# A change to a kernel

A Trainium2 kernel in raw Bass. Each change is traced through the code before it is run; then its result is given, and at the end why.

## The inputs

From the reference program:

~~~python
kernel_name = 'mk_vit_tower_postln_d1_tok_img768_r4_0e045a'
~~~

The reference program's inputs, by name, type and shape:

~~~text
x: float32 [64, 3, 224, 224]
L0_tok_W: float32 [192, 768]
L0_attn_log_slope: float32 [12]
L0_attn_Wq: float32 [192, 192]
L0_attn_Wk: float32 [192, 192]
L0_attn_Wv: float32 [192, 192]
L0_attn_Wo: float32 [192, 192]
L0_attn_Wg1: float32 [192, 16]
L0_attn_Wg2: float32 [16, 192]
L0_attn_ln_w: float32 [192]
L0_attn_ln_b: float32 [192]
L0_ffn_slots: float32 [64, 192]
L0_ffn_scale: float32 [64]
L0_ffn_fc1_weight: float32 [64, 192, 768]
L0_ffn_fc1_bias: float32 [64, 768]
L0_ffn_fc2_weight: float32 [64, 768, 192]
L0_ffn_fc2_bias: float32 [64, 192]
L0_ffn_norm_weight: float32 [192]
~~~

## The kernel

This version passes the check below. Parts that the changes do not touch are left out, as marked.

~~~python
from contextlib import ExitStack
import concourse.bass as bass
from concourse import mybir
F32 = mybir.dt.float32
F32R = mybir.dt.float32r
ALU = mybir.AluOpType
ACT = mybir.ActivationFunctionType
AX = mybir.AxisListType.X
NB, C_IN, IMG, PATCH = 64, 3, 224, 16
GRID = IMG // PATCH
TOK = GRID * GRID
T = TOK // 2
PT = 2 * TOK
NP = NB // 2
D = 192
KP = PATCH * PATCH * C_IN // 128
G = D // 2
H = 12
HD = D // H
HA = 8
HB = H - HA
DA, DB = HA * HD, HB * HD
COLS = PT + TOK
HX = HA + 2 * HB
RANK = 16
ZL, ZT = 32, 64
ZK = ZT + RANK
GZ = ZL + RANK
S = 64
F = 768
FH = F // 2
FJ = F // 128
NU = S // 2
RING = 6
TURNS, REST = NU // RING, NU % RING
assert RING % 2 == 0 and REST % 2 == 0
DEEP = 4
REGION = 34048
EARLY = 4
STAGE_AT = 4 * 24832
SLOT = 3 * F + 2 * FJ * D
U_SOON = 27
PARTS = ((0, 2 * DEEP), (2 * DEEP, NP))
Y2 = 3
assert RING % Y2 == 0
BANK = 512
EPS = 1e-5
assert 2 * DB == DA == 128
SC_AT = 2
K_AT, Q_AT, V_AT = (2, 0), (3, 1), (4, 5)
LG_AT = 2 * D
def vit_tower(nc, xT, W, Wq, Wk, Wv, Wo, Wg1, Wg2, log_slope, row_slope, ln_w, ln_b, slots, scale, fc1, fc1b, fc2, fc2b,
              norm_w, out):
    h2_dram = nc.dram_tensor("h2_dram", [NP, T, 4, D], F32, kind="Internal").ap()
    comb_dram = nc.dram_tensor("comb_dram", [NP, 128, TOK], F32, kind="Internal").ap()
    y2_dram = nc.dram_tensor("y2_dram", [S, 2, NP, D], F32, kind="Internal").ap()
    y2_rows = y2_dram.rearrange("(u s) a p d -> u (s a p) d", s=2)
    out_v = out.rearrange("b t d -> (b t) d").rearrange("(p x m) d -> p m x d", x=4, m=T)
    with ExitStack() as ctx:
        def sb(name, shape):
            return ctx.enter_context(nc.sbuf_tensor(name, shape, F32))
        def sb_r(name, shape):
            return ctx.enter_context(nc.sbuf_tensor(name, shape, F32R))
        def sem(name):
            return ctx.enter_context(nc.semaphore(name))
        ps = ctx.enter_context(nc.psum_tensor("ps", [128, 8, BANK], F32))
# ... lines 67 to 74 left out
        def placer(at):
            at = [at]
            def place(name, shape, dtype=F32):
                size = 4
                for n in shape[1:]:
                    size *= n
                t = nc.alloc_sbuf_tensor_at(name, shape, dtype, offset=at[0])
                at[0] += -(-size // 32) * 32
                assert at[0] <= region_at + 4 * fence.shape[1], (name, at[0] - region_at)
                return t
            return place
# ... lines 86 to 154 left out
        DT = sb("DT", [T, 2, 128])
        Lt, Lc, Ec, Cn = (sb(n, [T, 4, S]) for n in ("Lt", "Lc", "Ec", "Cn"))
# ... lines 157 to 192 left out
        nra_rdy, nrm_rdy, invn_rdy, cosc_rdy = (sem(n) for n in ("nra_rdy", "nrm_rdy", "invn_rdy", "cosc_rdy"))
        h2_stored = sem("h2_stored")
        tokT_mm, tokT_sb = sem("tokT_mm"), sem("tokT_sb")
        lg_mm, Lt_rdy, lneg_rdy = sem("lg_mm"), sem("Lt_rdy"), sem("lneg_rdy")
        Es_rdy, lrec_rdy = sem("Es_rdy"), sem("lrec_rdy")
        lt_mm, cmx_rdy, Lc_rdy, Ec_rdy = (sem(n) for n in ("lt_mm", "cmx_rdy", "Lc_rdy", "Ec_rdy"))
        csum_rdy, crec_rdy, Cn_rdy = sem("csum_rdy"), sem("crec_rdy"), sem("Cn_rdy")
        dt_mm, DT_sb = sem("dt_mm"), sem("DT_sb")
        y_mm, y_sb, yT_mm, yT_sb = sem("y_mm"), sem("y_sb"), sem("yT_mm"), sem("yT_sb")
        cb_mm, cb_sb, comb_stored = sem("cb_mm"), sem("cb_sb"), sem("comb_stored")
        w_loaded = [sem(f"w_loaded{n}") for n in range(RING)]
        pick_rdy, fc1_mm, gelu_rdy = sem("pick_rdy"), sem("fc1_mm"), sem("gelu_rdy")
# ... lines 205 to 213 left out
        def phase1(eng, step):
            step(0, False, False, False, False, True)
            step(1, True, False, False, False, True)
            step(2, True, True, False, False, True)
            step(3, True, True, True, False, True)
            with eng.Fori(4, NP - 1) as i:
                step(i, True, True, True, True, True)
            step(NP - 1, True, True, True, True, False)
        def phase2(eng, step):
            for n in range(RING):
                step(n, n, 0)
            with eng.Fori(1, TURNS) as v:
                for n in range(RING):
                    step(RING * v + n, n, v)
            for n in range(REST):
                step(RING * TURNS + n, n, TURNS)
        def phase3(eng, step):
            for n in range(DEEP):
                step(n, n, 0)
            with eng.Fori(1, NP // DEEP) as w:
                for n in range(DEEP):
                    step(DEEP * w + n, n, w)
        def at_start(w):
            return isinstance(w, int) and w == 0
        block = ctx.enter_context(nc.Block())
        @block.sync
        def _(sp):
# ... lines 241 to 258 left out
            def load_weights(u, n):
                sp.dma_start(w1v[n][:, :, :], fc1[u]).then_inc(w_loaded[n], 16)
                sp.dma_start(w2v[n][:, :, :, :], fc2[u]).then_inc(w_loaded[n], 16)
            def store_h2(j):
                sp.wait_ge(h2_rdy, 4 * j + 4)
                sp.dma_start(h2_dram[j], h2[:, :, :]).then_inc(h2_stored, 16)
            def store_comb(j):
                sp.wait_ge(cb_sb, j + 1)
                sp.dma_start(comb_dram[j], cst[:, :]).then_inc(comb_stored, 16)
            def load_x(i):
                sp.wait_ge(xl_rdy, KP * i)
                sp.dma_start(x_sb[:, :, :], xT[i]).then_inc(x_loaded, 16)
# ... lines 271 to 274 left out
            def step(i, d, e):
                if d:
                    store_h2(i - 2)
                load_x(i + 2)
                if e:
                    store_comb(i - 3)
# ... lines 281 to 284 left out
            step(1, False, False)
            step(2, True, False)
            with sp.Fori(3, NP - 2) as i:
                step(i, True, True)
            store_h2(NP - 4)
            store_comb(NP - 5)
# ... lines 291 to 306 left out
            def load_comb(p, n):
                sp.dma_start(cbuf[:, n], comb_dram[p]).then_inc(cbuf_loaded[n], 16)
            def load_h2(p, n):
                sp.dma_start(h2r[:, n], h2_dram[p]).then_inc(h2r_loaded[n], 16)
# ... lines 311 to 315 left out
            def slot_step(u, n):
                sp.wait_ge(fc2_mm, u + 1)
                load_weights(u + RING, n)
# ... lines 319 to 323 left out
            def load_y2(u0, u1, p0, p1, there):
                for a in range(2):
                    rows = slice(64 * a + 2 * u0, 64 * a + 2 * u1)
                    sp.dma_start(y2r[rows, p0:p1, :], y2_dram[2 * u0:2 * u1, a, p0:p1, :]).then_inc(there, 16)
# ... lines 328 to 346 left out
        def _(pool):
            pool.iota(dist[:, :], [[1, T]], base=0, channel_multiplier=-1,
                      allow_small_or_imprecise_dtypes=True).then_inc(dist_st, 1)
            pool.wait_ge(dist_st, 1)
            pool.iota(steps[:, :], [[1, T]], base=0, channel_multiplier=0,
                      allow_small_or_imprecise_dtypes=True).then_inc(dist_st, 1)
            pool.wait_ge(dist_st, 2)
            pool.iota(left[:, :], [[0, 1]], base=T, channel_multiplier=-1,
                      allow_small_or_imprecise_dtypes=True).then_inc(dist_st, 1)
            pool.wait_ge(ident_st, 1)
            pool.affine_select(out=ident[:, :], in_=ident[:, :], compare_op=ALU.not_equal, fill=1.0, base=0,
# ... lines 358 to 366 left out
            def split_x(i, chunks):
                for k in chunks:
                    pool.wait_ge(xh_rdy, 2 * i + k // (KP // 2) + 1)
                    pool.tensor_tensor(xl[:, k], x_sb[:, k], xh[:, k].bitcast(F32), ALU.subtract)\
                        .then_inc(xl_rdy, 1)
# ... lines 372 to 375 left out
            def causal_decays():
                pool.wait_ge(dec_exp, HX)
                pool.affine_select(out=dec[:, :, :], in_=dec[:, :, :], compare_op=ALU.is_ge, fill=0.0, base=0,
                                   pattern=[[0, HX], [1, T]], channel_multiplier=-1).then_inc(dec_rdy, 1)
            pool.wait_ge(expo_st, 4)
            def slot_norms():
                pool.wait_ge(sl_st, 1)
                pool.tensor_tensor(slst[:, 1:2], slst[:, 0:1], expo[0:S, 1, 0:1], ALU.pow).then_inc(sl_st, 1)
                pool.wait_ge(sl_st, 2)
                pool.tensor_scalar(slst[:, 1:2], slst[:, 1:2], EPS, None, ALU.max).then_inc(sl_st, 1)
            def step(i, c, d, e, f, more):
# ... lines 387 to 416 left out
                if d:
                    combine_weights(i - 2)
            def low_h(i, k):
                pool.wait_ge(hTh_rdy, 2 * i + k + 1)
                pool.tensor_tensor(hTl[:, k], hT[:, k], hTh[:, k].bitcast(F32), ALU.subtract).then_inc(hTl_rdy[k], 1)
            def inverse_norms(j):
                pool.wait_ge(nrm_rdy, j + 1)
                pool.tensor_tensor(invn[:, :], nrm[:, :], expo[0:T, 0], ALU.pow).then_inc(invn_rdy, 1)
            def first_norm(j, x):
                c = slice(x, 4, 2)
                pool.wait_ge(mv1_rdy, 4 * j + 2 * x + 2)
                pool.tensor_tensor(ve1[:, c], mv1[:, c, 1], expo[0:T, 3, c], ALU.add).then_inc(ve1_rdy, 1)
                pool.wait_ge(ve1_rdy, 2 * j + x + 1)
                pool.tensor_tensor(rstd1[:, c], ve1[:, c], expo[0:T, 0, c], ALU.pow).then_inc(rstd1_rdy, 1)
            def token_scales(j):
                pool.wait_ge(mv2_rdy, 4 * j + 4)
                pool.tensor_tensor(ve2[:, 0], mv2[:, :, 1], expo[0:T, 3], ALU.add).then_inc(ve2_rdy, 1)
                pool.tensor_scalar(ve2[:, 1], mv2[:, :, 1], 1.0 + EPS, EPS * EPS, ALU.mult, ALU.add)\
                    .then_inc(ve2_rdy, 1)
                pool.wait_ge(ve2_rdy, 2 * j + 2)
                if not (isinstance(j, int) and j == 0):
                    pool.wait_ge(cosc_rdy, j)
                pool.tensor_tensor(ra[:, :, :], ve2[:, :, :], expo[0:T, 0].unsqueeze(1).to_broadcast([T, 2, 4]),
                                   ALU.pow).then_inc(ra_rdy, 1)
            def scaled_tokens(j):
                pool.wait_ge(ra_rdy, j + 1)
                pool.wait_ge(gn_rdy, 4 * j + 4)
                if not (isinstance(j, int) and j == 0):
                    pool.wait_ge(y_mm, j)
                for t in range(4):
                    pool.tensor_tensor(xn[0:T, t], gn[0:T, t], amp[:, t:t + 1].to_broadcast([T, D]), ALU.mult)\
                        .then_inc(xn_rdy, 1)
            def combine_weights(j):
                pool.wait_ge(crec_rdy, j + 1)
                if not (isinstance(j, int) and j == 0):
                    pool.wait_ge(cb_mm, j)
                pool.tensor_tensor(Cn[:, :, :], Ec[:, :, :], crec[:, :].unsqueeze(2).to_broadcast([T, 4, S]),
                                   ALU.mult).then_inc(Cn_rdy, 1)
            phase1(pool, step)
            one, last = NP - 2, NP - 1
            first_norm(last, 0)
            inverse_norms(one)
            first_norm(last, 1)
            scaled_tokens(one)
            token_scales(last)
            combine_weights(one)
            inverse_norms(last)
            scaled_tokens(last)
            combine_weights(last)
            pool.wait_ge(bias1_rdy, 2)
            pool.wait_ge(pick_sum, 1)
            def slot_step(u, n, v):
                if not (isinstance(u, int) and u < 2):
                    pool.wait_ge(fc1_mm, u - 1)
                src = pick[:, :].rearrange("p (u s) -> p u s", s=2)
                pool.tensor_copy(pickb[:, n % 2, 0:2], src[:, u].unsqueeze(2).to_broadcast([128, 2, NB]))\
                    .then_inc(pick_rdy, 1)
                pool.tensor_copy(pickb[:, n % 2, 2:3], src[:, u, 0:1].unsqueeze(2).to_broadcast([128, 1, NB]))\
                    .then_inc(pick_rdy, 1)
            phase2(pool, slot_step)
            def out_rstd(p, n):
                pool.wait_ge(mv3_rdy, 4 * p + 4)
                pool.tensor_tensor(ve[0:T, n], mv3[:, n, :, 1], expo[0:T, 3], ALU.add).then_inc(ve4_rdy, 1)
                pool.wait_ge(ve4_rdy, p + 1)
                pool.tensor_tensor(rstd3[:, n], ve[0:T, n], expo[0:T, 0], ALU.pow).then_inc(rstd3_rdy, 1)
            def bias(p, n):
                pool.tensor_tensor(y2b[:, n], y2r[:, p], b2[:, :], ALU.add).then_inc(y2b_rdy, 1)
            pool.wait_ge(y2r_soon, 32 * NP // (2 * DEEP))
            pool.wait_ge(y2r_loaded[0], 32)
# ... lines 486 to 498 left out
        def _(act):
            act.wait_ge(slopes_loaded, 32)
            act.wait_ge(dist_st, 4)
            def decays(heads):
                for h in heads:
                    c = h if h < HA else HA + h
                    act.activation(dec[:, h, :], dist[:, :], ACT.Exp, scale=slope[:, c:c + 1]).then_inc(dec_exp, 1)
            def round_x(i, k):
                act.wait_ge(x_loaded, 16 * i + 16)
                c = slice(k * KP // 2, (k + 1) * KP // 2)
                act.activation(xh[:, c], x_sb[:, c], ACT.Copy).then_inc(xh_rdy, 1)
# ... lines 510 to 512 left out
            decays(range(H, HX))
            act.activation(kdec[:, :], slope[:, :], ACT.Exp, scale=left[:, 0:1]).then_inc(tables, 1)
            for g in range(2):
                act.activation(qdec[:, g], steps[:, :], ACT.Exp, scale=rslope[:, g:g + 1]).then_inc(tables, 1)
            act.wait_ge(parity_rdy, 2)
            act.wait_ge(zeroed, 2)
            def use_table(func):
                act.activation(warm[:, 1:2], warm[:, 0:1], func)
            def step(i, c, d, e, f, more):
# ... lines 522 to 525 left out
                if d:
                    second_norm(i - 2)
                turned_h(i)
                if d:
                    squares(i - 2)
                if d:
                    act.wait_ge(tokT_mm, i - 1)
                    act.activation(tokT[:, :, :], ps[0:G, 6:8, 0:PT], ACT.Copy).then_inc(tokT_sb, 1)
                act.wait_ge(hT_mm, 2 * i + 2)
                act.activation(kA[0:64, :], ps[64:128, 1, 0:PT], ACT.Copy).then_inc(hlo_sb, 1)
                use_table(ACT.Silu)
                act.wait_ge(hx_rdy, 2 * i + 2)
                act.activation(hTh[:, 1], hT[:, 1], ACT.Copy).then_inc(hTh_rdy, 1)
# ... lines 539 to 559 left out
                last.then_inc(q_sb, 1)
                if e:
                    combine_kept(i - 3, 0, f)
                if more:
                    round_x(i + 1, 1)
                if c:
                    act.wait_ge(og_sb, 2 * i)
                act.wait_ge(g_mm, 2 * i + 1)
                act.activation(gt[:, 0:PT], ps[:, 0, 0:PT], ACT.Tanh, scale=0.5).then_inc(g_sb, 1)
                act.wait_ge(g_mm, 2 * i + 2)
                for a in range(2):
                    last = act.activation(gt[DB * a:DB * a + DB, PT:COLS], ps[0:DB, 1, a * TOK:(a + 1) * TOK],
                                          ACT.Tanh, scale=0.5)
                last.then_inc(g_sb, 1)
                if d:
                    use_table(ACT.Exp)
                    slot_exponentials(i - 2)
                    if e:
                        slot_inputs_kept(i - 3, 1, 0)
                    dispatch(i - 2)
                    token_exponentials(i - 2)
            def turned_v(i, a):
                act.wait_ge(v_mm, 2 * i + a + 1)
                dst = vpad[:, 2 * a:2 * a + 2].rearrange("p t (j q d) -> p (t j) q d", q=4, d=HD)
                src = ps[0:T, V_AT[a], 0:2 * D].rearrange("p (j q d) -> p j q d", q=2, d=HD)
                act.activation(dst[:, :, 0:4:3, :], src, ACT.Silu).then_inc(v_sb, 1)
            def squares(j):
                for t in range(4):
                    act.wait_ge(gn_rdy, 4 * j + t + 1)
                    act.activation(ysq[:, t], gn[0:T, t], ACT.Square, accum_out=ss[:, t:t + 1]).then_inc(ss_rdy, 1)
            def second_norm(j):
                act.wait_ge(mur_rdy, j + 1)
                if not (isinstance(j, int) and j == 0):
                    act.wait_ge(h2_stored, 16 * j)
                for t in range(4):
                    act.activation(h2[0:T, t], t2[0:T, t], ACT.Identity, scale=ra[:, 0, t:t + 1],
                                   bias=mur[:, t:t + 1]).then_inc(h2_rdy, 1)
            def turned_h(i):
                act.wait_ge(hT_mm, 2 * i + 1)
                act.activation(hT[:, 0], ps[:, 0, 0:PT], ACT.Copy).then_inc(hT_sb, 1)
                act.wait_ge(hT_sb, i + 1)
                act.activation(hTh[:, 0], hT[:, 0], ACT.Copy).then_inc(hTh_rdy, 1)
            def slot_exponentials(j):
                act.wait_ge(lneg_rdy, j + 1)
                act.activation(Es[:, :], ps[:, 0, 0:TOK], ACT.Exp, bias=lneg[:, 0:1],
                               accum_out=lsum[:, 0:1]).then_inc(Es_rdy, 1)
            def token_exponentials(j):
                act.wait_ge(Lc_rdy, j + 1)
                act.activation(Ec[:, :, :], Lc[:, :, :], ACT.Exp).then_inc(Ec_rdy, 1)
            def dispatch(j):
                act.wait_ge(dt_mm, j + 1)
                act.activation(DT[:, :, :], ps[0:T, 0, 0:256].rearrange("p (c s) -> p c s", c=2),
                               ACT.Copy).then_inc(DT_sb, 1)
                act.wait_ge(lrec_rdy, j + 1)
                act.wait_ge(y_mm, j + 1)
                act.activation(ysb[:, :], ps[:, 1, 0:D], ACT.Identity, scale=lrec[:, 0:1]).then_inc(y_sb, 1)
            def combine_kept(j, bank, again):
                if again:
                    act.wait_ge(comb_stored, 16 * j)
                act.wait_ge(cb_mm, j + 1)
                act.activation(cst[:, :], ps[:, bank, 0:TOK], ACT.Copy).then_inc(cb_sb, 1)
            def slot_inputs_kept(j, bank, at):
                act.wait_ge(yT_mm, j + 1)
                for dst, c in ((yT0, slice(at, at + 2 * S)), (yT1, slice(at + 2 * S, at + 3 * S))):
                    act.activation(dst[:, :, :].rearrange("x s (a p) -> x a s p", a=2)[:, :, :, j],
                                   ps[:, bank, c].rearrange("x (a s) -> x a s", a=2), ACT.Copy).then_inc(yT_sb, 1)
            phase1(act, step)
            def token_rows(j):
                act.wait_ge(tokT_mm, j + 1)
                act.activation(tokT[:, :, :], ps[0:G, 6:8, 0:PT], ACT.Copy).then_inc(tokT_sb, 1)
            one, last = NP - 2, NP - 1
            for g, n in enumerate((slice(0, PT), slice(PT, COLS))):
                act.wait_ge(og_sb, 2 * last + 1 + g)
                act.activation(ogh[:, n], og[:, n], ACT.Copy).then_inc(ogh_rdy, 1)
            second_norm(one)
            squares(one)
            token_rows(one)
            slot_inputs_kept(one - 1, 0, TOK)
            combine_kept(one - 1, 0, True)
            use_table(ACT.Exp)
            slot_exponentials(one)
            dispatch(one)
            slot_inputs_kept(one, 5, 0)
            token_exponentials(one)
            squares(last)
            token_rows(last)
            second_norm(last)
            combine_kept(one, 4, True)
            slot_exponentials(last)
            dispatch(last)
            token_exponentials(last)
            slot_inputs_kept(last, 5, 0)
            combine_kept(last, 4, True)
            def slot_step(u, n, v):
                act.wait_ge(fc1_mm, u + 1)
                act.activation(hg[:, :].rearrange("p (x f) -> p x f", x=2), ps[:, 0:2, 0:FH], ACT.Gelu)\
                    .then_inc(gelu_rdy, 1)
                if not (isinstance(u, int) and u == 0):
                    store_y2(u - 1, (n - 1) % Y2)
            def store_y2(u, m):
                act.wait_ge(y2st_rdy, u + 1)
                act.dma_start(y2_rows[u], y2st[:, m, :]).then_inc(y2_stored[m], 16)
            phase2(act, slot_step)
            store_y2(NU - 1, (NU - 1) % Y2)
            def out_step(p, n, w):
                act.wait_ge(nb3_rdy, p + 1)
                act.wait_ge(rstd3_rdy, p + 1)
                if not at_start(w):
                    act.wait_ge(out_stored[n], 16 * w)
                for t in range(4):
                    act.activation(o_sb[:, n, t], res[:, n, t], ACT.Identity,
                                   bias=nb3[:, n, t:t + 1], scale=rstd3[:, n, t:t + 1]).then_inc(o_rdy, 1)
                act.wait_ge(o_rdy, 4 * p + 4)
                act.dma_start(out_v[p], o_sb[:, n]).then_inc(out_stored[n], 16)
            phase3(act, out_step)
        @block.vector
        def _(dve):
# ... lines 677 to 708 left out
            def value_weights():
                dve.wait_ge(v_loaded, 64)
                dve.tensor_copy(wvh[:, :, :], wvst[:, :, :]).then_inc(w_split, 1)
                dve.tensor_copy(gw[:, :], gst[:, :]).then_inc(w_split, 1)
                dve.wait_ge(w_split, 10)
                dve.tensor_tensor(wvl[:, :, :], wvst[:, :, :], wvh[:, :, :].bitcast(F32), ALU.subtract)\
                    .then_inc(w_split, 1)
                low = slice(ZL, GZ)
                dve.tensor_tensor(gw[low, :], gst[low, :], gw[low, :].bitcast(F32), ALU.subtract).then_inc(w_split, 1)
            def output_weights():
                dve.tensor_scalar(woh[:, :, :], wo[:, :, :], 0.5, None, ALU.mult).then_inc(wo_halved, 1)
                dve.wait_ge(wo_halved, 1)
                dve.scalar_tensor_tensor(wol[:, :, :], wo[:, :, :], 0.5, woh[:, :, :].bitcast(F32),
                                         ALU.mult, ALU.subtract).then_inc(wo_halved, 1)
            def slot_rows():
                dve.tensor_tensor_reduce(out=slq[:, :], in0=sl[:, :], in1=sl[:, :], scale=1.0, scalar=0.0,
                                         op0=ALU.mult, op1=ALU.add, accum_out=slst[:, 0:1]).then_inc(sl_st, 1)
                dve.tensor_copy(bias1[:, :], bst[:, :]).then_inc(bias1_rdy, 1)
                dve.wait_ge(bias1_rdy, 1)
                dve.tensor_tensor(bias1[S:128, :], bst[S:128, :], bias1[S:128, :].bitcast(F32), ALU.subtract)\
                    .then_inc(bias1_rdy, 1)
                dve.wait_ge(sl_st, 3)
                dve.reciprocal(slst[:, 2:3], slst[:, 1:2]).then_inc(sl_st, 1)
                dve.wait_ge(sl_st, 4)
                dve.tensor_scalar(slq[:, :], sl[:, :], slst[:, 2:3], slst[:, 3:4], ALU.mult, ALU.mult)\
                    .then_inc(sl_st, 1)
            def slots_kept():
                dve.wait_ge(slT_mm, 1)
                dve.tensor_copy(slT[:, :, :], ps[0:G, 5, 0:2 * S].rearrange("p (k s) -> p k s", k=2))\
                    .then_inc(slT_sb, 1)
            def tiles(x):
                return (x, 2 + x)
            def product_of(t):
                return ps[0:T, SC_AT + 2 * (t % 2) + t // 2, 0:D]
            def statistics(j, x):
                dve.wait_ge(wo_mm, 2 * j + x + 1)
                for t in tiles(x):
                    dve.bn_stats(st1[:, t, :], product_of(t))
            def first_norm(j, x):
                statistics(j, x)
                dve.drain()
                for t in tiles(x):
                    dve.bn_aggr(mv1[:, t, :], st1[:, t, :]).then_inc(mv1_rdy, 1)
                dve.wait_ge(mv1_rdy, 4 * j + 2 * x + 2)
                if x == 0 and not (isinstance(j, int) and j == 0):
                    dve.wait_ge(h2_rdy, 4 * j)
                for t in tiles(x):
                    dve.scalar_tensor_tensor(t2[0:T, t], product_of(t), mv1[:, t, 0:1], lnw[:, :],
                                             ALU.subtract, ALU.mult).then_inc(t1_rdy, 1)
            def residual(j, x):
                dve.wait_ge(rstd1_rdy, 2 * j + x + 1)
                for a, t in enumerate(tiles(x)):
                    dve.wait_ge(t1_rdy, 4 * j + 2 * x + a + 1)
                    dve.scalar_tensor_tensor(t2[0:T, t], t2[0:T, t], rstd1[:, t:t + 1], hb[0:T, t],
                                             ALU.mult, ALU.add).then_inc(t2_rdy, 1)
            def residual_statistics(j, x):
                for a, t in enumerate(tiles(x)):
                    dve.wait_ge(t2_rdy, 4 * j + 2 * x + a + 1)
                    dve.bn_stats(st2[:, t, :], t2[0:T, t])
                dve.drain()
                for t in tiles(x):
                    dve.bn_aggr(mv2[:, t, :], st2[:, t, :]).then_inc(mv2_rdy, 1)
            def tokens(j):
                dve.wait_ge(mv2_rdy, 4 * j + 4)
                if not (isinstance(j, int) and j == 0):
                    dve.wait_ge(xn_rdy, 4 * j)
                    dve.wait_ge(tokT_mm, j)
                    dve.wait_ge(ss_rdy, 4 * j)
                for t in range(4):
                    dve.scalar_tensor_tensor(gn[0:T, t], t2[0:T, t], mv2[:, t, 0:1], nw[:, :],
                                             ALU.subtract, ALU.mult).then_inc(gn_rdy, 1)
            def token_norms(j):
                dve.wait_ge(ss_rdy, 4 * j + 4)
                dve.wait_ge(ra_rdy, j + 1)
                dve.tensor_tensor(nra[:, :], ss[:, :], amp, ALU.mult).then_inc(nra_rdy, 1)
                dve.wait_ge(nra_rdy, j + 1)
                dve.tensor_tensor(nrb[:, :], nra[:, :], amp, ALU.mult).then_inc(nrb_rdy, 1)
                dve.wait_ge(nrb_rdy, j + 1)
                dve.tensor_scalar(nrm[:, :], nrb[:, :], EPS * EPS, None, ALU.max).then_inc(nrm_rdy, 1)
            def mean_shifts(j):
                dve.wait_ge(ra_rdy, j + 1)
                dve.scalar_tensor_tensor(mur[:, :], mv2[:, :, 0], -1.0, rstd2, ALU.mult, ALU.mult).then_inc(mur_rdy, 1)
            def cosine_scales(j):
                dve.wait_ge(invn_rdy, j + 1)
                dve.tensor_tensor(cosc[:, :], amp, invn[:, :], ALU.mult).then_inc(cosc_rdy, 1)
            def summed_h(i):
                dve.wait_ge(hlo_sb, i + 1)
                for x in range(2):
                    dve.tensor_tensor(hT[64 * x:64 * x + 64, 1], ps[0:64, 1, 0:PT], kA[0:64, :],
                                      ALU.add)                        .then_inc(hx_rdy, 1)
            def decay(i, k):
                if k == 2:
                    dve.wait_ge(val_mm, 3 * i + 1)
                dve.wait_ge(sc_mm, 3 * i + k + 1)
                src = ps[0:T, SC_AT:SC_AT + 4, 0:PT].rearrange("p r (c n) -> p r c n", c=2)
                dst = p_sb[:, k % 2].rearrange("p c (r n) -> p r c n", r=4)
                heads = dec[:, 0:HA] if k < 2 else dec[:, HA:HX]
                rate = heads.rearrange("p (r b) n -> p r (b n)", b=2)
                dve.tensor_tensor(dst, src, rate.unsqueeze(2).to_broadcast([T, 4, 2, TOK]), ALU.mult)\
                    .then_inc(p_rdy, 1)
            def gated(i, g):
                c = slice(0, PT) if g == 0 else slice(PT, COLS)
                dve.wait_ge(pv_mm, 2 * i + g + 1)
                dve.wait_ge(g_sb, 2 * i + g + 1)
                dve.scalar_tensor_tensor(og[:, c], gt[:, c], 1.0, ps[:, 6 + g, 0:(PT, TOK)[g]],
                                         ALU.add, ALU.mult).then_inc(og_sb, 1)
            def cosines(j):
                dve.wait_ge(lg_mm, j + 1)
                dve.wait_ge(cosc_rdy, j + 1)
                lg = ps[0:T, 6:8, LG_AT:LG_AT + 2 * S].rearrange("p x (t s) -> p x t s", s=S)
                dve.tensor_tensor(Lt[:, :, :].rearrange("p (t x) s -> p x t s", x=2), lg,
                                  cosc[:, :].rearrange("p (x t) -> p x t", x=2).unsqueeze(3)
                                  .to_broadcast([T, 2, 2, S]), ALU.mult).then_inc(Lt_rdy, 1)
            def shifted_logits(j):
                dve.wait_ge(Lt_rdy, j + 1)
                dve.reduce_max(cmx[:, :], Lt[:, :, :], AX).then_inc(cmx_rdy, 1)
                dve.wait_ge(cmx_rdy, j + 1)
                dve.tensor_tensor(Lc[:, :, :], Lt[:, :, :], cmx[:, :].unsqueeze(2).to_broadcast([T, 4, S]),
                                  ALU.subtract).then_inc(Lc_rdy, 1)
            def slot_maxima(j):
                dve.wait_ge(lt_mm, j + 1)
                dve.reduce_max(lneg[:, :], ps[:, 0, 0:TOK], AX, negate=True).then_inc(lneg_rdy, 1)
            def slot_sums(j):
                dve.wait_ge(Es_rdy, j + 1)
                dve.reciprocal(lrec[:, :], lsum[:, :]).then_inc(lrec_rdy, 1)
            def token_sums(j):
                dve.wait_ge(Ec_rdy, j + 1)
                dve.reduce_sum(csum[:, :], Ec[:, :, :], AX).then_inc(csum_rdy, 1)
                dve.wait_ge(csum_rdy, j + 1)
                dve.reciprocal(crec[:, :], csum[:, :]).then_inc(crec_rdy, 1)
            def step(i, c, d, e, f, more):
                if d:
                    mean_shifts(i - 2)
                if c:
                    for g, n in enumerate((slice(0, PT), slice(PT, COLS))):
# ... lines 844 to 860 left out
                if d:
                    token_norms(i - 2)
                if c:
                    residual(i - 1, 1)
                    residual_statistics(i - 1, 1)
                if d:
                    cosine_scales(i - 2)
                dve.wait_ge(zh_rdy, i + 1)
                dve.tensor_tensor(zs[ZT:ZK, :], ps[DB:DB + RANK, Q_AT[1], 0:PT], zs[0:RANK, :].bitcast(F32),
# ... lines 870 to 888 left out
                if d:
                    cosines(i - 2)
                decay(i, 1)
                if d:
# ... lines 893 to 910 left out
                    token_sums(i - 2)
            phase1(dve, step)
            one, last = NP - 2, NP - 1
            mean_shifts(one)
            for g, n in enumerate((slice(0, PT), slice(PT, COLS))):
                dve.wait_ge(ogh_rdy, 2 * last + 1 + g)
                dve.tensor_tensor(ogl[:, n], og[:, n], ogh[:, n].bitcast(F32), ALU.subtract).then_inc(ogl_rdy, 1)
            tokens(one)
            first_norm(last, 0)
            token_norms(one)
            first_norm(last, 1)
            residual(last, 0)
            cosine_scales(one)
            cosines(one)
            residual(last, 1)
            residual_statistics(last, 0)
            residual_statistics(last, 1)
            slot_maxima(one)
            tokens(last)
            slot_sums(one)
            shifted_logits(one)
            token_norms(last)
            mean_shifts(last)
            token_sums(one)
            cosine_scales(last)
            cosines(last)
            slot_maxima(last)
            shifted_logits(last)
            slot_sums(last)
            token_sums(last)
            def slot_step(u, n, v):
                m = n % Y2
                dve.wait_ge(tr_mm, u + 1)
                dve.tensor_copy(hgT[:, :, :].rearrange("p (x j) b -> p x (j b)", x=2), ps[:, 2:4, 0:FH])\
                    .then_inc(hgT_rdy, 1)
                if not (isinstance(u, int) and u < Y2):
                    dve.wait_ge(y2_stored[m], 16 * (RING // Y2 * v + n // Y2))
                dve.wait_ge(fc2_mm, u + 1)
                dve.tensor_copy(y2st[:, m], ps[:, 4 + n % 2, 0:D]).then_inc(y2st_rdy, 1)
            phase2(dve, slot_step)
            def out_step(p, n, w):
                dve.wait_ge(cmb_mm, p + 1)
                dve.wait_ge(h2r_loaded[n], 16 * w + 16)
                if not at_start(w):
                    dve.wait_ge(o_rdy, 4 * (p + 1 - DEEP))
                dve.tensor_tensor(res[0:T, n].rearrange("p (x t) d -> p x (t d)", x=2),
                                  ps[0:T, 2 * n:2 * n + 2, 0:2 * D],
                                  h2r[:, n].rearrange("p (x t) d -> p x (t d)", x=2), ALU.add)\
                    .then_inc(res_rdy, 1)
                dve.wait_ge(res_rdy, p + 1)
                for t in range(4):
# ... lines 962 to 967 left out
            def shift(p, n):
                dve.wait_ge(rstd3_rdy, p + 1)
                dve.scalar_tensor_tensor(nb3[:, n], mv3[:, n, :, 0], -1.0, rstd3[:, n],
                                         ALU.mult, ALU.mult).then_inc(nb3_rdy, 1)
# ... lines 972 to 974 left out
        def _(pe):
            pe.wait_ge(ident_st, 2)
            def idle_products(bank, count):
                for _ in range(count):
                    pe.matmul(ps[:, bank, 0:128], ident[:, :], ident[:, :], start=True, stop=True)
            def product(out, hi, lo, x_hi, x_lo, start, stop):
                pe.matmul(out, hi, x_lo, start=start, stop=False)
                pe.matmul(out, lo, x_hi, start=False, stop=False)
                return pe.matmul(out, hi, x_hi, start=False, stop=stop)
            KEYS = (K_AT, wkh, wkl, (slice(0, DA), slice(DA, D)), k_mm)
            QUERIES = (Q_AT, wqh, wql, (slice(0, DA), slice(DA, D + GZ)), q_mm)
            def projected(i):
                pe.wait_ge(hTl_rdy[0], i + 1)
                for banks, hi, lo, groups, done in (KEYS, QUERIES):
                    for bank, m in zip(banks, groups):
                        if bank == Q_AT[1]:
                            pe.wait_ge(hx_rdy, 2 * i + 2)
                        product(ps[0:m.stop - m.start, bank, 0:PT], hi[:, 0, m], lo[:, 0, m], hTh[:, 0], hTl[:, 0],
                                True, False)
                h_turned(i, 1)
                pe.wait_ge(hTl_rdy[1], i + 1)
# ... lines 996 to 1004 left out
            def rows_of_v(i, a):
                for t in (2 * a, 2 * a + 1):
                    for k in range(2):
                        n = slice(t * T, (t + 1) * T)
                        mm = product(ps[0:T, V_AT[a], (t % 2) * D:(t % 2) * D + D],
                                     hTh[:, k, n], hTl[:, k, n], wvh[:, k], wvl[:, k], k == 0, k == 1)
                mm.then_inc(v_mm, 1)
            def gate(i):
                pe.wait_ge(q_sb, 2 * i + 2)
                pe.wait_ge(zl_rdy, i + 1)
                pe.matmul(ps[:, 0, 0:PT], gw[:, 0:DA], zs[:, :], start=True, stop=True).then_inc(g_mm, 1)
                pe.matmul(ps[0:DB, 1, 0:PT], gw[:, DA:D], zs[:, :], start=True, stop=True).then_inc(g_mm, 1)
            def slots_turned():
                pe.wait_ge(ident_st, 2)
                pe.wait_ge(sl_st, 5)
                for k in range(2):
                    mm = pe.transpose(ps[0:G, 5, k * S:(k + 1) * S], slq[:, k * G:(k + 1) * G], ident[0:S, 0:S])
                mm.then_inc(slT_mm, 1)
            def project_out(j, x):
# ... lines 1024 to 1026 left out
                for a in range(2):
                    n = slice((2 * a + x) * T, (2 * a + x + 1) * T)
                    product(ps[0:T, SC_AT + 2 * x + a, 0:D], ogh[:, n], ogl[:, n], woh[:, 0], wol[:, 0], True, False)
                n = slice(PT + x * T, PT + (x + 1) * T)
                for o, w in ((ogh, wol), (ogl, woh), (ogh, woh)):
# ... lines 1032 to 1052 left out
            def scores(i, k, c):
# ... lines 1054 to 1059 left out
                for mt in range(2):
                    n = slice(k * TOK + mt * T, k * TOK + mt * T + T) if k < 2 else slice(mt * T, mt * T + T)
                    for r in range(4):
                        rows = slice(32 * r, 32 * r + 32)
                        keys, queries = (kA, qA) if k < 2 else (kB, qB)
                        mm = pe.matmul(ps[0:T, SC_AT + r, mt * TOK:(mt + 1) * TOK].rearrange("p (b n) -> p b n", b=2),
                                       keys[rows, n], queries[rows, :, n], start=True, stop=True)
                mm.then_inc(sc_mm, 1)
            def keys_turned(i):
                pe.wait_ge(k_sb, 2 * i + 2)
                for a in range(2):
                    pe.transpose(ps[0:T, 6, a * DA:(a + 1) * DA], kA[:, a * TOK:a * TOK + T], ident[:, :])
                pe.transpose(ps[0:T, 6, 2 * DA:2 * D], kB[:, 0:T], ident[:, :]).then_inc(kt_mm, 1)
            def states(i):
                pe.wait_ge(kts_rdy, i + 1)
                for x in range(3):
                    for r in range(4):
                        a, pair = (x, r) if x < 2 else (r // 2, HA // 2 + r % 2)
                        v = vpad[:, 2 * a].rearrange("p (j q d) -> p j q d", q=4, d=HD)
                        mm = pe.matmul(ps[32 * r:32 * r + 32, 7, 2 * HD * x:2 * HD * x + 2 * HD]
                                       .rearrange("p (q d) -> p q d", q=2),
                                       kts[:, x * DA + 32 * r:x * DA + 32 * r + 32], v[:, pair, 0:4:3, :],
                                       start=True, stop=True)
                mm.then_inc(s_mm, 1)
            def values(i, k):
# ... lines 1085 to 1099 left out
            def carried_ready(i):
                pe.wait_ge(s_sb, i + 1)
                pe.wait_ge(qd_rdy, 2 * i + 2)
            def carried(i, g):
                for x in ((0, 1), (2,))[g]:
                    for r in range(4):
                        rows, at = slice(32 * r, 32 * r + 32), (x * TOK if x < 2 else 0) + T
                        mm = pe.matmul(ps[rows, 6 + g, at:at + T], state[rows, x], qd[rows, x],
                                       start=False, stop=(x > 0))
                mm.then_inc(pv_mm, 1)
            def slot_inputs_turned(j, bank, at):
                pe.wait_ge(y_sb, j + 1)
                pe.transpose(ps[:, bank, at:at + 2 * S], ysb[:, 0:128], ident[:, :])
                for odd in range(2):
                    mm = pe.matmul(ps[64 * odd:64 * odd + 64, bank, at + 2 * S:at + 3 * S], ysb[:, 128:D],
                                   ident[:, odd:128:2], start=True, stop=True)
                mm.then_inc(yT_mm, 1)
            def combine_turned(j, bank):
                pe.wait_ge(Cn_rdy, j + 1)
                for k in range(2):
                    mm = pe.transpose(ps[:, bank, k * T:(k + 1) * T], Cn[:, 2 * k:2 * k + 2, :], ident[0:T, 0:T])
                mm.then_inc(cb_mm, 1)
            def token_features(j):
                pe.wait_ge(gn_rdy, 4 * j + 4)
                for t in range(4):
                    for k in range(2):
                        mm = pe.transpose(ps[0:G, 6 + k, t * T:(t + 1) * T], gn[0:T, t, k * G:(k + 1) * G],
                                          ident[0:T, 0:T])
                mm.then_inc(tokT_mm, 1)
            def logits(j):
                pe.wait_ge(tokT_sb, j + 1)
                for t in range(4):
                    at = LG_AT + S * (t % 2)
                    for k in range(2):
                        mm = pe.matmul(ps[0:T, 6 + t // 2, at:at + S], tokT[0:G, k, t * T:(t + 1) * T], slT[:, k, :],
                                       start=(k == 0), stop=(k == 1))
                mm.then_inc(lg_mm, 1)
            def logits_turned(j):
                pe.wait_ge(Lt_rdy, j + 1)
                for k in range(2):
                    mm = pe.transpose(ps[:, 0, k * T:(k + 1) * T], Lt[0:T, 2 * k:2 * k + 2, :], ident[0:T, 0:T])
                mm.then_inc(lt_mm, 1)
            def dispatch_turned(j):
                pe.wait_ge(Es_rdy, j + 1)
                for k in range(2):
                    mm = pe.transpose(ps[0:T, 0, 128 * k:128 * k + 128], Es[:, k * T:(k + 1) * T], ident[:, :])
                mm.then_inc(dt_mm, 1)
            def slot_inputs(j):
                pe.wait_ge(xn_rdy, 4 * j + 4)
                pe.wait_ge(DT_sb, j + 1)
                for k in range(2):
                    for a in range(2):
                        mm = pe.matmul(ps[64 * a:64 * a + 64, 1, 0:D], DT[:, k, 64 * a:64 * a + 64],
                                       xn[0:T, 2 * a + k], start=(k == 0), stop=(k == 1))
                mm.then_inc(y_mm, 1)
            def h_turned(i, k):
# ... lines 1156 to 1161 left out
                else:
                    pe.wait_ge(hx_rdy, 2 * i + 2)
                    for mt in range(2):
                        for a in range(2):
                            rows, at, n = slice(64 * a, 64 * a + 64), mt * D + 128, (2 * a + mt) * T
                            mm = pe.matmul(ps[0:T, 6 + a, at:at + 64], hT[rows, 1, n:n + T],
                                           ident[rows, rows], start=True, stop=True)
            def step(i, c, d, e, f, more):
                embed(i, 0, c, e)
# ... lines 1171 to 1198 left out
                if e:
                    combine_turned(i - 3, 0)
                scores(i, 1, c)
                if e:
                    pe.wait_ge(cb_sb, i - 2)
                gate(i)
                if d:
# ... lines 1206 to 1208 left out
                if d:
                    pe.wait_ge(g_sb, 2 * i + 1)
                    logits_turned(i - 2)
                scores(i, 2, c)
                carried_ready(i)
# ... lines 1214 to 1226 left out
                carried(i, 1)
            def drain():
                one, last = NP - 2, NP - 1
                idle_products(0, 8)
                project_out(last, 0)
                token_features(one)
                project_out(last, 1)
                combine_turned(one - 1, 0)
                slot_inputs_turned(one - 1, 0, TOK)
                logits(one)
                idle_products(1, 6)
                pe.wait_ge(cb_sb, one)
                pe.wait_ge(yT_sb, 2 * one)
                logits_turned(one)
                idle_products(1, 8)
                dispatch_turned(one)
                idle_products(1, 2)
                slot_inputs(one)
                pe.wait_ge(t1_rdy, 4 * NP)
                slot_inputs_turned(one, 5, 0)
                idle_products(2, 8)
                token_features(last)
                idle_products(2, 4)
                logits(last)
                combine_turned(one, 4)
                idle_products(2, 2)
                logits_turned(last)
                idle_products(2, 6)
                dispatch_turned(last)
                idle_products(2, 2)
                slot_inputs(last)
                pe.wait_ge(yT_sb, 2 * last)
                slot_inputs_turned(last, 5, 0)
                pe.wait_ge(cb_sb, last)
                combine_turned(last, 4)
            idle_products(7, 18)
            pe.wait_ge(w_split, 4)
            phase1(pe, step)
            drain()
            pe.wait_ge(cb_sb, NP)
            pe.wait_ge(yT_sb, 2 * NP)
            def half_of(s, x):
                return s if x == 0 else 1 - s
            def fc2_pair(u, n):
                pe.wait_ge(hgT_rdy, u + 1)
                if not (isinstance(u, int) and u < 2):
                    pe.wait_ge(y2st_rdy, u - 1)
                for k in range(FJ):
                    for s in range(2):
                        at = 64 * half_of(s, k // 3)
                        mm = pe.matmul(ps[64 * s:64 * s + 64, 4 + n % 2, 0:D], hgT[:, k, at:at + 64],
                                       w2v[n][:, s, k], start=(k == 0), stop=(k == FJ - 1))
                mm.then_inc(fc2_mm, 1)
            def slot_step(u, n, v):
                start = isinstance(u, int) and u == 0
                pe.wait_ge(w_loaded[n], 32 * v + 32)
                pe.wait_ge(pick_rdy, 2 * u + 2)
                if not start:
                    pe.wait_ge(gelu_rdy, u)
                y_u = yT0[:, :, :].rearrange("p (u s) b -> p u s b", s=2)
                for x in range(2):
                    f = slice(x * FH, (x + 1) * FH)
                    pe.matmul(ps[:, x, 0:FH], pickb[:, n % 2, x:x + 2].rearrange("p s b -> p (s b)"), bias1[:, f],
                              start=True, stop=False)
                for x in range(2):
                    f = slice(x * FH, (x + 1) * FH)
                    for s in range(2):
                        at = 64 * half_of(s, x)
                        pe.matmul(ps[at:at + 64, x, 0:FH], y_u[:, u, s], w1v[n][:, s, f], start=False, stop=False)
                for x in range(2):
                    f = slice(x * FH, (x + 1) * FH)
                    for s in range(2):
                        at, half = 64 * half_of(s, x), slice(64 * s, 64 * s + 64)
                        mm = pe.matmul(ps[at:at + 64, x, 0:FH], yT1[half, u], w1v[n][half, 2, f],
                                       start=False, stop=True)
                mm.then_inc(fc1_mm, 1)
                if not start:
                    fc2_pair(u - 1, (n - 1) % RING)
                pe.wait_ge(gelu_rdy, u + 1)
                if not start:
                    pe.wait_ge(hgT_rdy, u)
                for k in range(FJ):
                    mm = pe.transpose(ps[:, 2 + k // 3, (k % 3) * 128:(k % 3) * 128 + 128],
                                      hg[:, 128 * k:128 * k + 128], ident[:, :])
                mm.then_inc(tr_mm, 1)
            for u in range(NU):
                slot_step(u, u % RING, u // RING)
            fc2_pair(NU - 1, (NU - 1) % RING)
            pe.wait_ge(hgT_rdy, NU)
            def out_step(p, n, w):
                pe.wait_ge(cbuf_loaded[n], 16 * w + 16)
                pe.wait_ge(y2b_rdy, p + 1)
                if not at_start(w):
                    pe.wait_ge(res_rdy, p + 1 - DEEP)
                for t in range(4):
                    a, k = t // 2, t % 2
                    mm = pe.matmul(ps[0:T, 2 * n + a, k * D:(k + 1) * D],
                                   cbuf[64 * a:64 * a + 64, n, k * T:(k + 1) * T],
                                   y2b[64 * a:64 * a + 64, n, :], start=True, stop=True)
                mm.then_inc(cmb_mm, 1)
            phase3(pe, out_step)
N_LOADS = 10
def kernel(**inputs):
# ... lines 1330 to 1334 left out
    def rows(w):
        return np.stack([w[0:128], np.concatenate([w[128:D], w[128:D]])], axis=1)
    slope = g["L0_attn_log_slope"]
    arrays = {
# ... lines 1339 to 1347 left out
        "row_slope": np.stack([np.repeat(slope[0:HA], HD), np.tile(np.repeat(slope[HA:H], HD), 2)], axis=1),
# ... lines 1349 to 1363 left out
    for name, a in arrays.items():
        feed[f"in_{name}"] = np.ascontiguousarray(a)
        aps.append(nc.dram_tensor(f"in_{name}", list(a.shape), F32, kind="ExternalInput").ap())
    out = nc.dram_tensor("out", [NB, TOK, D], F32, kind="ExternalOutput").ap()
# ... lines 1368 to 1371 left out
~~~

## The check

Each version is built for the chip and then run in the instruction-level simulator with its race detector on. The run must end, and the outputs must be finite and agree with the reference within bounds. A version can fail by a data race, a semaphore race, a deadlock, NaN or inf, wrong values, a read of memory that it has not written, or a refusal by the build. The simulator fills memory that was never written with NaN and refuses most reads of bytes that still belong to an earlier tile.

## Change 1, to the kernel above

~~~diff
--- before.py
+++ after.py
@@ -459,9 +459,9 @@
             first_norm(last, 1)
             scaled_tokens(one)
             token_scales(last)
-            combine_weights(one)
             inverse_norms(last)
             scaled_tokens(last)
+            combine_weights(one)
             combine_weights(last)
             pool.wait_ge(bias1_rdy, 2)
             pool.wait_ge(pick_sum, 1)
@@ -577,6 +577,7 @@
                     if e:
                         slot_inputs_kept(i - 3, 1, 0)
                     dispatch(i - 2)
+                    slot_inputs_scaled(i - 2)
                     token_exponentials(i - 2)
             def turned_v(i, a):
                 act.wait_ge(v_mm, 2 * i + a + 1)
@@ -610,6 +611,7 @@
                 act.wait_ge(dt_mm, j + 1)
                 act.activation(DT[:, :, :], ps[0:T, 0, 0:256].rearrange("p (c s) -> p c s", c=2),
                                ACT.Copy).then_inc(DT_sb, 1)
+            def slot_inputs_scaled(j):
                 act.wait_ge(lrec_rdy, j + 1)
                 act.wait_ge(y_mm, j + 1)
                 act.activation(ysb[:, :], ps[:, 1, 0:D], ACT.Identity, scale=lrec[:, 0:1]).then_inc(y_sb, 1)
@@ -636,20 +638,21 @@
             token_rows(one)
             slot_inputs_kept(one - 1, 0, TOK)
             combine_kept(one - 1, 0, True)
-            use_table(ACT.Exp)
             slot_exponentials(one)
             dispatch(one)
+            squares(last)
+            slot_inputs_scaled(one)
+            token_rows(last)
             slot_inputs_kept(one, 5, 0)
             token_exponentials(one)
-            squares(last)
-            token_rows(last)
-            second_norm(last)
             combine_kept(one, 4, True)
             slot_exponentials(last)
             dispatch(last)
+            slot_inputs_scaled(last)
             token_exponentials(last)
             slot_inputs_kept(last, 5, 0)
-            combine_kept(last, 4, True)
+            second_norm(last)
+            combine_kept(last, 6, True)
             def slot_step(u, n, v):
                 act.wait_ge(fc1_mm, u + 1)
                 act.activation(hg[:, :].rearrange("p (x f) -> p x f", x=2), ps[:, 0:2, 0:FH], ACT.Gelu)\
@@ -928,16 +931,16 @@
             slot_maxima(one)
             tokens(last)
             slot_sums(one)
+            token_norms(last)
+            cosine_scales(last)
             shifted_logits(one)
-            token_norms(last)
-            mean_shifts(last)
+            cosines(last)
             token_sums(one)
-            cosine_scales(last)
-            cosines(last)
             slot_maxima(last)
             shifted_logits(last)
             slot_sums(last)
             token_sums(last)
+            mean_shifts(last)
             def slot_step(u, n, v):
                 m = n % Y2
                 dve.wait_ge(tr_mm, u + 1)
@@ -1244,26 +1247,26 @@
                 slot_inputs(one)
                 pe.wait_ge(t1_rdy, 4 * NP)
                 slot_inputs_turned(one, 5, 0)
-                idle_products(2, 8)
+                idle_products(2, 3)
                 token_features(last)
-                idle_products(2, 4)
+                idle_products(2, 6)
                 logits(last)
+                idle_products(2, 6)
+                logits_turned(last)
                 combine_turned(one, 4)
-                idle_products(2, 2)
-                logits_turned(last)
-                idle_products(2, 6)
+                idle_products(2, 5)
                 dispatch_turned(last)
                 idle_products(2, 2)
                 slot_inputs(last)
+                idle_products(2, 4)
                 pe.wait_ge(yT_sb, 2 * last)
                 slot_inputs_turned(last, 5, 0)
-                pe.wait_ge(cb_sb, last)
-                combine_turned(last, 4)
+                idle_products(2, 6)
             idle_products(7, 18)
             pe.wait_ge(w_split, 4)
             phase1(pe, step)
             drain()
-            pe.wait_ge(cb_sb, NP)
+            pe.wait_ge(cb_sb, NP - 1)
             pe.wait_ge(yT_sb, 2 * NP)
             def half_of(s, x):
                 return s if x == 0 else 1 - s
@@ -1293,6 +1296,8 @@
                     for s in range(2):
                         at = 64 * half_of(s, x)
                         pe.matmul(ps[at:at + 64, x, 0:FH], y_u[:, u, s], w1v[n][:, s, f], start=False, stop=False)
+                if start:
+                    combine_turned(NP - 1, 6)
                 for x in range(2):
                     f = slice(x * FH, (x + 1) * FH)
                     for s in range(2):
~~~

### Trace

1. Hunks in order.
 - Pool tail: `combine_weights(one)` moves behind `scaled_tokens(last)` (Cn, Ec, crec; `crec_rdy`, `cb_mm`, `Cn_rdy`).
 - ACT `step` and `dispatch`: the ysb write is split out as `slot_inputs_scaled` (bank 1, lrec, `y_sb`).
 - ACT tail: a warm-up `use_table` goes, `squares(last)` and `token_rows(last)` move up, `second_norm(last)` moves down, and `combine_kept(last, ...)` reads bank 6 instead of 4.
 - DVE tail: `token_norms`, `cosine_scales`, `cosines` of last move up and `mean_shifts(last)` goes to the end (Lt, Lc, cosc, mur).
 - PE drain: idle products in bank 2 change, `logits_turned(last)` goes before `combine_turned(one, 4)`, and `combine_turned(last, 4)` with its `cb_sb` wait goes.
 - PE before phase 2: `cb_sb` wait NP becomes NP - 1.
 - PE `slot_step`: at u = 0, `combine_turned(NP - 1, 6)` enters between fc1 products.

2. Numbers: NP = 32, one = 30, last = 31. In the loop, `dispatch(i - 2)` is followed at once by `slot_inputs_scaled(i - 2)`. For i = 2, 15 and 31 the instruction order is as before. All three dispatch calls (loop, one, last) have their partner, so `y_sb` still ends at 32.

3. Can the moved pool block deadlock? Pool runs `scaled_tokens(30)`, `token_scales(31)`, `inverse_norms(31)`, `scaled_tokens(31)`, `combine_weights(30)`. `inverse_norms(31)` needs `nrm_rdy` 32 from DVE `token_norms(31)`. That needs `ss_rdy` 128 from ACT `squares(31)` and `ra_rdy` 32 from the pool block already passed. `squares(31)` needs `gn_rdy` 128 from DVE `tokens(31)`, which sits before `slot_sums(30)`. `tokens(31)` needs `xn_rdy` 124, `tokT_mm` 31 and `ss_rdy` 124, all from the one-stage. `scaled_tokens(31)` needs `y_mm` 31 from PE `slot_inputs(30)`, which needs `xn_rdy` 124 and `DT_sb` 31. No edge returns to a later pool line.

4. ACT and PE in that stretch. ACT after `dispatch(30)` waits for `squares(31)`, then `lrec_rdy` 31 and `y_mm` 31. DVE reaches `slot_sums(30)` after `tokens(31)`, so lrec arrives. `token_rows(31)` wants `tokT_mm` 32; PE gets there after `slot_inputs_turned(30, 5, 0)`, whose `y_sb` 31 ACT has just given. `logits(31)` then takes `tokT_sb` 32. `slot_inputs_kept(30)` wants `yT_mm` 31, already posted. This stretch runs through.

5. DVE `shifted_logits(30)` then `cosines(31)` then `token_sums(30)`. `cosines(31)` needs `lg_mm` 32 and `cosc_rdy` 32; both come from step 4 and from pool `inverse_norms(31)`. PE then passes `logits_turned(31)` on `Lt_rdy` 32 and only afterwards waits `Cn_rdy` 31 in `combine_turned(30, 4)`. The old PE order would have had PE wait for Cn(30) while DVE sat in `cosines(31)`; that wait would also have resolved, as `logits(31)` comes earlier. `token_sums(30)` needs `Ec_rdy` 31, and ACT `token_exponentials(30)` precedes `combine_kept(30, 4)`. So `crec_rdy` 31, `Cn_rdy` 31, `cb_mm` 31 follow.

6. Lt: `cosines(31)` overwrites what `logits_turned(30)` and `shifted_logits(30)` read. `slot_maxima(30)` waited `lt_mm` 31 for the first. The second is an earlier read on the same DVE queue; the Trainium skill describes that queue as strict FIFO, with the next op starting after the pipe empties unless held rules let it start earlier. A later write cannot overtake an earlier streamed read here. The second Lt read is one instruction back, so this is the thinnest DVE ordering, yet a write behind a read.

7. Is Ec safe, now that pool reads Ec(30) later? `token_exponentials(31)` waits only `Lc_rdy` 32, but ACT first runs `combine_kept(30, 4, True)`, with `act.wait_ge(cb_mm, j + 1)` at 31. `combine_turned(30)` waits `Cn_rdy` 31, posted by the pool read of Ec and crec. DVE's own Ec(30) read precedes `slot_maxima(31)`, hence precedes Lc(31). Rewriting crec needs `Ec_rdy` 32, which is behind the same chain. Cn(31) waits `cb_mm` 31. All are ordered.

8. Lc(31) overwrites Lc(30), which ACT reads in `token_exponentials(30)`; `token_sums(30)` waited `Ec_rdy` 31 first. lsum(31) is written after ACT waited `lrec_rdy` 31. ysb(31) follows ACT's `yT_mm` 31 wait. `slot_inputs(31)` rewrites bank 1 after PE's `y_sb` 31 wait.

9. `mean_shifts(31)` now ends DVE's tail. mur(30) was read by `second_norm(30)`, and `first_norm(31, 0)` waited `h2_rdy` 124. mv2 and ra have no further writer. ACT's `second_norm(31)` waits `mur_rdy` 32; DVE needs `Ec_rdy` 32 before it, and `token_exponentials(31)` stands ahead of `second_norm(31)` on ACT. This closes, provided the SP store of h2(31) does not stand ahead of the comb(29) store. ACT now needs `comb_stored` 480 before it makes h2(31). The order of those final SP lines is left out; the printed pattern stores h2(j) with comb(j - 1), which would put comb(29) earlier.

10. Bank 6 at u = 0. Earlier contents: tokT(31) columns, read by ACT before `tokT_sb` 32, which PE `logits(31)` awaited; logits(31), read by DVE before `Lt_rdy` 32, which `logits_turned(31)` awaited. So `combine_turned(31, 6)` overwrites bytes no engine still reads. The transposes fall inside open fc1 groups, but those are in banks 0 and 1. By the Trainium skill, `first_mm` and transposes clear only the bank they write, so the partial sums survive.

11. Bank 0 to 5 at the relaxed `cb_sb` wait of 31. Bank 4 was last read by `combine_kept(30, 4)`, exactly count 31. Bank 5 is closed by `yT_sb` 64. Bank 0's DT(31) read is closed by `DT_sb` 32 in `slot_inputs(31)`, bank 1's by `y_sb` 32 in `slot_inputs_turned(31)`. Idle products in bank 2 follow `t1_rdy` 128. No collision appears.

12. Could ACT and PE block each other at the new place? ACT at `combine_kept(31, 6, True)` waits `comb_stored` 496 and `cb_mm` 32. PE posts it inside `slot_step(0)` after `cb_sb` 31, `yT_sb` 64, `pick_rdy` 2, `w_loaded[0]` 32. ACT's `slot_inputs_kept(31, 5, 0)` comes first, so `yT_sb` is met. Pool reaches pick after `combine_weights(31)`, whose `crec_rdy` 32 is independent of PE phase 2. PE waits `gelu_rdy` 1 only after the transposes, so ACT can go on to Gelu.

13. `w_loaded[0]` must not be behind SP's store of comb(31), which needs `cb_sb` 32. The SP lines for the first loads are left out, as are the waits that guard them against region buffers. No fault can be read there.

14. Bank 6's next writer is `out_step` at n = 3. ACT's copy precedes its Gelu in a FIFO, and PE's `gelu_rdy` waits cover it. cst is rewritten only after `comb_stored` 496. The removed `use_table` writes only warm; the Activation LUTs page says that a load is put before every activation that needs one.

15. The printed order closes in every count. The riskiest new access is the bank 6 transpose inside `slot_step(0)`, closed by `pe.wait_ge(Lt_rdy, j + 1)` before it and by `act.wait_ge(cb_mm, j + 1)` after it. The remaining doubt is the left-out SP order, where a fault would be a deadlock. The forecast is a pass.

Verdict before the run: it passes the check (chance of passing: 79 in 100).

### Result

The version failed with a data race.

~~~text
RaceCondition: Single-core race (core 0)
WRITE(Lt) without proper synchronization with prior op READ(Lt) which is DVE instruction #1724, but this WRITE is only synchronized with DVE instructions through #1723.
Prior Instruction I-2414 : DVE TensorTensor wait:S[cmx_rdy]>=31 out=[dt.float32@Lc_set:[[256, 98], [1, 256]]] in=[dt.float32@Lt_set:[[256, 98], [1, 256]], dt.float32@cmx_set:[[4, 98], [1, 4], [0, 64]]] op=AluOpType.subtract  update:S[Lc_rdy]++1
Current Instruction I-2417 : DVE TensorTensor wait:S[cosc_rdy]>=32 out=[dt.float32@Lt_set:[[256, 98], [64, 2], [128, 2], [1, 64]]] in=[dt.float32@ps_set+3456:[[4096, 98], [512, 2], [1, 128]], dt.float32@cosc_set:[[4, 98], [1, 4], [0, 64]]] op=AluOpType.mult  update:S[Lt_rdy]++1
~~~

## Trying a fix

The message names a write of `Lt` by I-2417, the multiply of `cosines(last)`, unsynchronized with a read of `Lt` by I-2414, the subtract of `shifted_logits(one)`. That read is DVE instruction #1724, while the write is ordered only through #1723. The change set `cosines(last)` directly behind `shifted_logits(one)`. Its waits, `lg_mm` 32 and `cosc_rdy` 32, do not cover the subtract, whose increment makes `Lc_rdy` 31. Before the change, `token_sums(one)` stood between: its `Ec_rdy` 31 comes from ACT, which had waited for `Lc_rdy` 31. Step 6 took queue order as enough. The repair can supply a DVE wait for `Lc_rdy` 31, which is `last`, before `cosines(last)`. A wait there keeps the new order; the loop still passes `token_sums` first. The other moved DVE calls show no such gap.

~~~diff
--- before.py
+++ after.py
@@ -935,4 +935,5 @@
             cosine_scales(last)
             shifted_logits(one)
+            dve.wait_ge(Lc_rdy, last)
             cosines(last)
             token_sums(one)
~~~

The subtract of `shifted_logits(one)` itself raises `Lc_rdy` to 31, so the wait always ends and orders the read of `Lt` before the write. The next increment comes from `shifted_logits(last)`, later on DVE, so the wait has no racing count. The overwrites of `cosc`, `cmx`, `csum`, `lrec` and `Ec` have chains of their own. What remains is a fault hidden behind this one, likely in the left-out SP order or its guards on reused space. Chance of passing: 82 in 100.

The patched version passed the check.

The run confirms that a wait for `Lc_rdy` 31 closes the reported race and that no further fault shows in this check; the patched version was not run on a chip. The patch cures the fault: the wait counts the reading subtract itself. Every line of the change stays. Moving `cosines(last)` back behind `token_sums(one)` would also order the pair, but takes back part of the change. The forecast's doubt about the SP order was a guess at left-out lines.

## Why change 1 failed

The rule is the race detector's: a DVE write must be synchronized with an earlier DVE read of the same bytes, and queue position does not count. The last DVE completion proven before the overwrite was that of the `reduce_max`, through `cmx_rdy`. The passing order had the proof through ACT, by way of `dve.wait_ge(Ec_rdy, j + 1)` in `token_sums(one)`.

Harm on a chip is unclear: the VectorE page of the Trainium skill measures stale same-engine read-after-write and says that an instruction that is not held starts before the pipe has emptied, but this pair is a write after a read.

The trace in hindsight. Step 6 reached the exact pair and closed it wrongly: "A later write cannot overtake an earlier streamed read here." It took FIFO issue as completion, although its own clause "unless held rules let it start earlier" left that open. It named no semaphore for the subtract. The code shows the habit of waiting on DVE's own results: `dve.wait_ge(cmx_rdy, j + 1)`, `dve.wait_ge(csum_rdy, j + 1)`. The change also moved `token_rows(last)` ahead of `token_exponentials(one)` on ACT, so `lg_mm` 32 no longer carries the proof either.

Step 5 wrote down the new order, `shifted_logits(30)` then `cosines(31)` then `token_sums(30)`, and tested it for deadlock only. It never asked which ordering left with the moved `token_sums(one)`. Step 15 therefore ranked the bank 6 transpose as riskiest, and its claim that "The printed order closes in every count" does not hold for `Lt`. The patched version passed with that one pair ordered, so the run showed no second fault.

To carry over. When a block with a cross-engine wait moves behind a write on the same DVE queue, list the accesses to the overwritten bytes that the wait had transitively proven complete, and find for each another proof of completion before the overwrite. A direct wait, a chain of waits through another engine or a drain can give it, and one proof may cover several accesses.
